# A change to a kernel

A Trainium2 kernel in raw Bass. Each change is traced through the code before it is run; then its result is given, and at the end why.

## The inputs

From the reference program:

~~~python
kernel_name = 'mk_decoder_postln_d1_seqx_r2_44c2c3'
~~~

The reference program's inputs, by name, type and shape:

~~~text
x: float32 [2, 1024, 512]
ctx_1024: float32 [2, 2048, 512]
L0_attn_Wq: float32 [512, 512]
L0_attn_bq: float32 [512]
L0_attn_Wk: float32 [512, 512]
L0_attn_bk: float32 [512]
L0_attn_Wv: float32 [512, 512]
L0_attn_bv: float32 [512]
L0_attn_Wo: float32 [512, 512]
L0_attn_bo: float32 [512]
L0_xattn_wq: float32 [512, 512]
L0_xattn_wk: float32 [512, 512]
L0_xattn_wv: float32 [512, 512]
L0_xattn_wo: float32 [512, 512]
L0_xattn_bo: float32 [512]
L0_ffn_router_w: float32 [512, 8]
L0_ffn_router_b: float32 [8]
L0_ffn_w1: float32 [8, 512, 1024]
L0_ffn_b1: float32 [8, 1024]
L0_ffn_w2: float32 [8, 1024, 512]
L0_ffn_b2: float32 [8, 512]
~~~

## The kernel

This version passes the check below. Parts that the changes do not touch are left out, as marked.

~~~python
# ... lines 1 to 3 stand in the diff
from concourse import mybir
F32 = mybir.dt.float32
F32R = mybir.dt.float32r
I32 = mybir.dt.int32
U32 = mybir.dt.uint32
ALU = mybir.AluOpType
ACT = mybir.ActivationFunctionType
AX = mybir.AxisListType
P = 128
B, T, M, D = 2, 1024, 2048, 512
H, DH = 16, 32
HG = P // DH
NG = H // HG
NC = D // P
NT = T // P
NTOK = B * T
MT = M // P
HALF = 512
NH = T // HALF
HT = NT // NH
MCH = M // HALF
# ... lines 25 to 27 left out
NS = CAP // P
SLOTS = E * CAP
TABLES = 4
SCALE = float(DH) ** -0.5
EPS = 1e-5
STK = 3 * DH
SHIFT = 2
RSQRT_MAGIC = 0x5F3759DF
PASSES = 3
PIECE = HALF // 8
PIECES = HALF // PIECE
# ... lines 39 to 44 stand in the diff
EO = 3
class Semaphore:
    def __init__(self, sem):
        self.sem, self.value = sem, 0
class Signal:
    def __init__(self, on, by=1):
        self.on, self.sem, self.by, self.at = on, on.sem, by, {}
# ... lines 52 to 54 left out
    def __getitem__(self, key):
        return self.sem, self.at[key if isinstance(key, tuple) else (key,)]
# ... lines 57 to 61 left out
    def wait_ge(self, sem, value):
        if self.seen.get(id(sem), 0) < value:
            self.seen[id(sem)] = value
            self.engine.wait_ge(sem, value)
class Steps:
    def __init__(self, engine, sem):
        self.engine, self.sem, self.value = engine, sem, 0
# ... lines 69 to 81 left out
def program(nc, t):
    ctx = ExitStack()
    with ctx:
        def signal(name, by=1):
            return Signal(Semaphore(ctx.enter_context(nc.semaphore(name))), by)
        def signals(name, n, by=1):
            return [signal(f"{name}{i}", by) for i in range(n)]
# ... lines 89 to 96 left out
        zero_row_parts = nc.dram_tensor("zero_row_parts", (SHIFT, M), F32).ap()
# ... lines 98 to 103 left out
        def bank(i):
            return pairs[i // 2][:, i % 2, :]
# ... lines 106 to 120 left out
        max4 = sb("max4", [P, NT, HG, MCH])
        top = sb("top", [P, NT, HG])
        max_parts = sb("max_parts", [P, NT, SHIFT, HG])
# ... lines 124 to 127 left out
        k_stack, q_stack = [put("k_stack0", [P, HG, M], F32R)], [put("q_stack0", [P, HG, T], F32R)]
        v_grp = put("v_grp", [P, MT, P])
        probs = [[put(f"probs_{name}{i}", [P, HG, HALF]) for i in range(n)] for name, n in (("sum", 3), ("add", 3))]
        shift_rows = put("shift_rows", [SHIFT * HG, HALF], F32R)
# ... lines 132 to 149 left out
        before = put("before", [P, HT + 1, E])
# ... lines 151 to 177 left out
        den = put("den", [P, H])
# ... lines 179 to 201 left out
        b2s = [put(f"b2s{i}", [P, D]) for i in range(2)]
        yf = Shelf(nc, loop_base)("y_final", [P, B * NT, D])
# ... lines 204 to 210 stand in the diff
        scratch_init = signal("scratch_init", (TABLES + 2) * 16)
        x_first, wk_first = signals("x_first", NC, 16), signals("wk_first", NC, 16)
# ... lines 213 to 231 left out
        x1_turned, x1_t_done = signal("x1_turned"), signal("x1_t_done")
        xq_summed, ctx_k_summed = signal("xq_summed"), signal("ctx_k_summed")
# ... lines 234 to 242 stand in the diff
        top_hi, shift_copied = signals_on("shift_parts", 2)
        shift_turned = signal("shift_turned")
        scored, exp_done = signal("scored"), signal("exp_done")
        num_summed, num_copied = signal("num_summed"), signal("num_copied")
        pair_added, divided, top_lo = signals_on("pool_done", 3)
        last_pair_added = signal("last_pair_added")
        den_summed, den_copied = signal("den_summed"), signal("den_copied")
# ... lines 250 to 272 left out
        signals_of = {
# ... lines 274 to 292 left out
            "store_x1": lambda b, h: (x1_biased, x1_out[h]),
            "turn_x1": lambda b, h, k: (x1_turned, x1_t_done),
# ... lines 295 to 319 stand in the diff
            "x2": lambda b, h, k: (x2_done,),
            "store_x2": lambda b, h: (x2_out[h],),
# ... lines 322 to 353 left out
        bank_of, held_before, holder = {}, {}, {}
        part_slot, part_before, part_last = {}, {}, [None, None]
        gates = {}
        def do(stage, *key, ring=None):
            unit = (stage, *key)
            if ring is not None:
                take_bank(unit, ring.next())
            if stage in SHARED:
                s = len(part_slot) % 2
                part_slot[unit], part_before[unit], part_last[s] = s, part_last[s], unit
            plan.append(unit)
            for x in signals_of[stage](*key) if stage in signals_of else ():
                x.expect(unit if stage in SHARED and x in (part_hi, part_lo, *part_out) else key)
        def take_bank(unit, i):
            bank_of[unit], held_before[unit], holder[i] = i, holder.get(i), unit
# ... lines 369 to 374 left out
            def next(self):
                self.turn += 1
                return self.banks[(self.turn - 1) % len(self.banks)]
        def emptied(unit):
            return emptied_by[unit[0]][unit if unit[0] in SHARED else unit[1:]]
        def together(main, beside, beside_units, first, last):
            done = 0
            for i, _ in enumerate(main):
                while done < min(beside_units, beside_units * (i + 1 - first) // (last - first)):
                    next(beside, None)
                    done += 1
            for _ in beside:
                pass
        main_bank, side_bank = Ring(0, 1, 2, 3), Ring(4, 5, 6, 7)
# ... lines 389 to 468 left out
        def context(b):
            for mc in range(MCH):
                m = chunk_of(b, mc)
                load_chunk(m + 2)
                for u in range(NG):
                    i = main_bank.next()
                    take_bank(("ctx_k", b, mc, u), i)
                    do("ctx_k_first", b, mc, u)
                    yield
                    do("ctx_k", b, mc, u)
                    yield
                    i = main_bank.next()
                    take_bank(("ctx_v", b, mc, u), i)
                    do("ctx_v_first", b, mc, u)
                    yield
                    do("ctx_v", b, mc, u)
                    split_chunk(m + 1, u)
                    yield
# ... lines 487 to 523 stand in the diff
        def fetch_rows(b, h):
            do("fetch_rows", b, h)
            yield
# ... lines 527 to 557 left out
        def side():
            while sides:
                try:
                    next(sides[0])
                    return
                except StopIteration:
# ... lines 564 to 572 stand in the diff
                if g == NG - 1:
# ... lines 574 to 583 stand in the diff
            for _, job, key in due:
# ... lines 585 to 598 stand in the diff
        do("load_bias")
# ... lines 600 to 613 left out
        for _ in linear_attention_sums(0):
            pass
        together(linear_attention_sums(1), attention_rows(0), ROW_UNITS, 0, SUM_UNITS)
        together(context(0), attention_rows(1), ROW_UNITS, 0, CONTEXT_UNITS - 2 * NG)
# ... lines 618 to 713 stand in the diff
        do("fetch_b1")
        while sides:
            side()
        gates["tail"] = [x.now() for x in (divided, xo_summed, xo_added, x2_done, x2_t_done, logits_done, logits_summed,
# ... lines 718 to 770 left out
        def tile_of(n):
            return slice(n * P, (n + 1) * P)
# ... lines 773 to 780 left out
            return wk_first[c][c] if name == "k" else w_in[name][name]
# ... lines 782 to 795 stand in the diff
            pe = Waits(nc.tensor)
            def free_bank(*unit):
                if held_before[unit]:
                    pe.wait_ge(*emptied(held_before[unit]))
                return bank(bank_of[unit])
            def accumulate(out, operands, start=True, stop=True):
                for n, (lhsT, rhs) in enumerate(operands):
                    done = nc.tensor.matmul(out, lhsT, rhs, start=start and n == 0,
                                            stop=stop and n == len(operands) - 1)
                return done
# ... lines 806 to 876 left out
            def ctx_v_first(b, mc, u):
                out = free_bank("ctx_v", b, mc, u)
                terms = ctx_v_terms(b, mc, u)
                accumulate(out, terms[:len(terms) // 2], stop=False)
            def ctx_v(b, mc, u):
# ... lines 882 to 949 stand in the diff
            def turn_x2(b, h, k):
                out = free_bank("turn_x2", b, h, k)
# ... lines 952 to 969 left out
            def up(e, f):
                first = bank_of["up", e, f] // 2
# ... lines 972 to 1002 left out
        def _(_eng):
# ... lines 1004 to 1095 left out
            def rsqrt_of_variances(n, first=0):
                cols = slice(first, first + n)
# ... lines 1098 to 1113 left out
            def split_part(stage, *key):
                unit = (stage, *key)
                hi, lo = out_parts[part_slot[unit]]
# ... lines 1117 to 1141 stand in the diff
            def rows(b, h, k, last):
                row = y_nat[h][:, k, :]
                dve.wait_ge(*xo_summed[b, h, k, last])
                dve.wait_ge(*y_in[h][b, h])
                V.tensor_tensor(row, bank(bank_of["rows", b, h, k, last]), row, ALU.add).then_inc(xo_added.sem, 1)
                if last:
                    if k == 0 and (b or h):
                        dve.wait_ge(*x2_done[b, h - 1, HT - 1] if h else x2_done[b - 1, NH - 1, HT - 1])
# ... lines 1150 to 1287 left out
        def _(_eng):
# ... lines 1289 to 1326 left out
            def split_part(summed, unit):
# ... lines 1328 to 1331 left out
                S.activation(out_parts[s][0][:, :], bank(bank_of[unit]), ACT.Copy).then_inc(part_hi.sem, 1)
# ... lines 1333 to 1336 left out
            def ctx_v(b, mc, u):
                s = u % 2
                act.wait_ge(*ctx_v_summed[b, mc, u])
                act.wait_ge(*queries_done[B * NH - 1, NG - 1])
                if b or mc or u >= 2:
# ... lines 1342 to 1384 stand in the diff
                act.wait_ge(*shift_ready[b, h])
                S.activation(row, row, ACT.Identity, bias=neg_shift[:, k:k + 1], scale=rs_y[:, k:k + 1]) \
                    .then_inc(x2_done.sem, 1)
            def turn_x2(b, h, k):
# ... lines 1389 to 1391 left out
                S.activation(x2_t[k % 2][:, :, :].rearrange("p c n -> p (c n)"), bank(bank_of["turn_x2", b, h, k]),
                             ACT.Copy).then_inc(x2_t_done.sem, 1)
            def route_exp(b, h):
                act.wait_ge(*logits_shifted[b, h])
                S.activation(ex8[:, :, :], lg[:, :, :], ACT.Exp).then_inc(router_exp.sem, 1)
# ... lines 1397 to 1413 left out
            def up(e, f):
                first = bank_of["up", e, f] // 2
# ... lines 1416 to 1425 left out
            def final(q):
                Q4 = B * NT // 4
                first = q % 2 * Q4
                act.wait_ge(*final_shift[q])
                for n in range(Q4):
                    row = yf[:, q * Q4 + n, :]
                    done = S.activation(row, row, ACT.Identity, bias=neg_shift[:, first + n:first + n + 1],
                                        scale=rs_y[:, first + n:first + n + 1])
# ... lines 1434 to 1450 left out
        def _(_eng):
            pool, G = Waits(nc.gpsimd), nc.gpsimd
            def load_consts():
                for tile, src in ((identity, t["identity"]), (same_head, t["same_head"]), (head_of, t["head_of"]),
# ... lines 1455 to 1457 left out
                    G.dma_start(tile[:, :], src).then_inc(const_in.sem, 16)
                G.dma_start(router_bias[:, :], t["L0_ffn_router_b"].partition_broadcast(P)).then_inc(const_in.sem, 16)
                G.dma_start(router_w[:, :, :], t["L0_ffn_router_w"].rearrange("(c p) e -> p c e", p=P)) \
                    .then_inc(const_in.sem, 16)
                for rows_of_table in slot_tables:
                    G.dma_start(rows_of_table, t["table_init"]).then_inc(scratch_init.sem, 16)
                G.dma_start(x2_rows[NTOK:, :], t["zeros"]).then_inc(scratch_init.sem, 16)
                G.dma_start(y_rows[NTOK:, :], t["zeros"]).then_inc(scratch_init.sem, 16)
# ... lines 1466 to 1468 left out
            def fetch_x(b, h):
                pool.wait_ge(*x_in[h][b, h])
                pool.wait_ge(*bias_in[()])
# ... lines 1472 to 1497 stand in the diff
                                num_c[:, tile_of(k)], den_c[:, tile_of(k)], ALU.mult).then_inc(divided.sem, 1)
# ... lines 1499 to 1508 left out
            def gather(e, i):
# ... lines 1510 to 1514 left out
                turn = e * NS + i
# ... lines 1516 to 1518 left out
            def down(e, i):
                turn = e * NS + i
# ... lines 1521 to 1534 left out
        def _(_eng):
            sp, Q = Waits(nc.sync), nc.sync
# ... lines 1537 to 1548 left out
            def load_weight(name):
                src, tile = {"v": ("wv_t", w_raw["v"]), "q": ("wq_t", w_raw["q"]), "o": ("wo_t", wo),
# ... lines 1551 to 1574 left out
            def store_x1(b, h):
                first = b * T + h * HALF
                sp.wait_ge(*x1_biased[b, h])
                Q.dma_start(x1_rows[first:first + HALF, :].rearrange("(n p) d -> p n d", p=P), x_nat[h][:, :, :]) \
                    .then_inc(x1_out[h].sem, 16)
            def store_parts(unit, dest):
                s = part_slot[unit]
                sp.wait_ge(*part_lo[unit])
                for part, tile in enumerate(out_parts[s]):
                    Q.dma_start(dest[:, part], tile[:, :].bitcast(F32)).then_inc(part_out[s].sem, 16)
            def xq(b, h, g):
                store_parts(("xq", b, h, g), q_parts[b, g * HG:(g + 1) * HG, :, :, h * HALF:(h + 1) * HALF])
            def ctx_k(b, mc, u):
                store_parts(("ctx_k", b, mc, u), k_parts[b, u * HG:(u + 1) * HG, :, :, mc * HALF:(mc + 1) * HALF])
            def ctx_v(b, mc, u):
                s = u % 2
# ... lines 1591 to 1631 stand in the diff
                if b:
                    sp.wait_ge(*x2_out[h][b - 1, h])
                    sp.wait_ge(*x2_turned[b - 1, h, HT - 1])
                first = (b * NT + h * HT) * P
                Q.dma_start(y_nat[h][:, :, :], x1_rows[first:first + HT * P, :].rearrange("(n p) d -> p n d", p=P)) \
                    .then_inc(y_in[h].sem, 16)
            def store_x2(b, h):
                first = (b * NT + h * HT) * P
                sp.wait_ge(*x2_done[b, h, HT - 1])
# ... lines 1641 to 1643 left out
            def fetch_w1(e):
                if e:
                    sp.wait_ge(*w1_split[e - 1, NC - 1])
                Q.dma_start(w1_raw[:, :, :], t["L0_ffn_w1"][e].rearrange("(c p) f -> p c f", p=P)).then_inc(w1_in.sem, 16)
# ... lines 1648 to 1715 left out
~~~

## The check

Each version is built for the chip and then run in the instruction-level simulator with its race detector on. The run must end, and the outputs must be finite and agree with the reference within bounds. A version can fail by a data race, a semaphore race, a deadlock, NaN or inf, wrong values, a read of memory that it has not written, or a refusal by the build. The simulator fills memory that was never written with NaN and refuses most reads of bytes that still belong to an earlier tile. The race detector takes semaphore waits and drains, with what follows from them, as order. Queue order serves between TensorE's matmuls and transposes, except in the row-tile case below; on another engine it does not order a compute instruction's write after an earlier compute instruction's read, whatever the distance. It also counts as data races, when nothing orders them, two engines on one PSUM bank and 32-partition quadrant, reads included; two matmuls from different row tiles of one tiling mode into one bank and quadrant; and two Pool instructions in which different Q7 cores both read or both write the same 16 partitions, the cores being counted from each operand's start partition. A wait on an engine's compute instruction covers its earlier compute instructions. Most reads of SBUF or PSUM bytes last written under another tensor's name are refused, padding included.

## Change 1, to the kernel above

~~~diff
--- before.py
+++ after.py
@@ -1,3 +1,4 @@
+import itertools
 import numpy as np
 from contextlib import ExitStack
 import concourse.bass as bass
@@ -39,6 +40,8 @@
 SHARE = P // PIECE
 SHIFT_BLOCKS = 2
 VQ = 4
+PLACES = 4
+MAXIMA_AHEAD = 24
 VT = MT // VQ
 HC = CAP // 2
 NUM, DEN = 6, 7
@@ -204,7 +207,14 @@
         chunks = [t["x_t"][b][:, h * HALF:(h + 1) * HALF] for b in range(B) for h in range(NH)] + \
                  [t["ctx_t"][b][:, c * HALF:(c + 1) * HALF] for b in range(B) for c in range(MCH)]
         groups = [(b, g) for b in range(B) for g in range(NG)]
-        steps = [(h, mt) for h in range(NH) for mt in range(MT)]
+        turns = [(n, h) for n in range(NG) for h in range(NH)] + \
+                [(n, h) for h in range(NH) for n in range(NG, B * NG)]
+        turn_of = {key: turn for turn, key in enumerate(turns)}
+        stays = [n for i, (n, _) in enumerate(turns) if not i or turns[i - 1][0] != n]
+        stay_of = list(itertools.accumulate(int(i > 0 and turns[i - 1][0] != n) for i, (n, _) in enumerate(turns)))
+        last_of = {stay: turn for turn, stay in enumerate(stay_of)}
+        first_of = {stay: last_of[stay - 1] + 1 if stay else 0 for stay in last_of}
+        LAST = len(turns) - 1
         def chunk_of(b, mc):
             return B * NH + b * MCH + mc
         const_in = signal("const_in", 12 * 16)
@@ -234,9 +244,9 @@
         part_hi, part_lo = signal("part_hi"), signal("part_lo")
         ctx_v_summed, ctx_v_copied = signal("ctx_v_summed"), signal("ctx_v_copied")
         k_in = [signals(f"k_in{i}_", MCH, 32) for i in range(2)]
-        q_in = [signals(f"q_in{i}_", NH, 48) for i in range(2)]
+        q_in = signals("q_in", PLACES, 48)
         v_in = signals("v_in", VQ, 16)
-        shift_in = [signals(f"shift_in{i}_", NH, 32) for i in range(2)]
+        shift_in = signals("shift_in", PLACES, 32)
         ones_in, xwo_in, y_in = signals("ones_in", 2, 64), signal("xwo_in", 16), signals("y_in", NH, 16)
         max_scored, max_taken = signal("max_scored"), signal("max_taken")
         top_taken, inverted = signals_on("tops_inverses", 2)
@@ -295,25 +305,25 @@
             "xq": lambda b, h, g: (xq_summed, part_hi, part_lo, part_out[part_slot["xq", b, h, g]]),
             "ctx_k": lambda b, mc, u: (ctx_k_summed, part_hi, part_lo, part_out[part_slot["ctx_k", b, mc, u]]),
             "ctx_v": lambda b, mc, u: (ctx_v_summed, ctx_v_copied, v_out[u % 2]),
-            "load_k": lambda n, c: (k_in[n % 2][c],),
-            "load_q": lambda n, h: (q_in[n % 2][h],),
-            "load_v": lambda n, c: (v_in[c],),
-            "one_rows": lambda n: (ones_in[n],),
+            "load_k": lambda stay, c: (k_in[stay % 2][c],),
+            "load_q": lambda t: (q_in[t % PLACES],),
+            "load_v": lambda stay, c: (v_in[c],),
+            "one_rows": lambda i: (ones_in[i],),
             "load_xwo": lambda: (xwo_in,),
             "zero_counts": lambda: (counts_zero,),
-            "max": lambda n, mc, nt, j: (max_scored, max_taken),
-            "shift_high": lambda n, h: (top_taken, top_hi),
-            "shift_low": lambda n, h: (top_lo,),
-            "shift": lambda n, h: (shift_turned, shift_copied),
-            "load_shift": lambda n, h: (shift_in[n % 2][h],),
-            "score": lambda n, s, j: (scored, exp_done),
-            "num": lambda n, s: (num_summed,),
-            "copy_num": lambda n, h: (num_copied,),
-            "add_pair": lambda n, s: (last_pair_added if n == len(groups) - 1 else pair_added,),
-            "den": lambda n, s: (den_summed,),
-            "copy_den": lambda n, h: (den_copied,),
-            "invert": lambda n, h, q: (inverted,),
-            "divide": lambda n, h, k: (divided,),
+            "max": lambda t, mc, k, j: (max_scored, max_taken),
+            "shift_high": lambda t: (top_taken, top_hi),
+            "shift_low": lambda t: (top_lo,),
+            "shift": lambda t: (shift_turned, shift_copied),
+            "load_shift": lambda t: (shift_in[t % PLACES],),
+            "score": lambda t, s, j: (scored, exp_done),
+            "num": lambda t, s: (num_summed,),
+            "copy_num": lambda t: (num_copied,),
+            "add_pair": lambda t, s: (last_pair_added if t == LAST else pair_added,),
+            "den": lambda t, s: (den_summed,),
+            "copy_den": lambda t: (den_copied,),
+            "invert": lambda t, q: (inverted,),
+            "divide": lambda t, k: (divided,),
             "fetch_rows": lambda b, h: (y_in[h],),
             "rows": lambda b, h, k, last: (xo_summed, xo_added),
             "row_shift": lambda b, h: (shift_ready,),
@@ -487,37 +497,42 @@
         CONTEXT_UNITS = MCH * 4 * NG
         next_score_bank, next_s_bank = Ring(0, 1, 2), Ring(3, 4, 5)
         MAX_UNITS = MCH * HT * HG
-        def prepare(n, h, ring):
+        max_bank = side_bank
+        def maxima_of(t):
             for mc in range(MCH):
-                for nt in range(h * HT, (h + 1) * HT):
+                for k in range(HT):
                     for j in range(HG):
-                        do("max", n, mc, nt, j, ring=ring)
+                        do("max", t, mc, k, j, ring=max_bank)
+                        if (mc, k, j) == (MCH - 1, HT - 1, HG - 1):
+                            do("shift_high", t)
                         yield
-            do("shift_high", n, h)
-        def shift_low(n, h):
-            do("shift_low", n, h)
-        def shift(n, h, ring):
-            do("shift", n, h, ring=ring)
-            do("load_shift", n, h)
-        def load_k(n, c):
-            if n < len(groups) and c < MCH:
-                do("load_k", n, c)
-        def load_q(n, h):
-            if n < len(groups):
-                do("load_q", n, h)
-        def load_v(n, c):
-            if n < len(groups):
-                do("load_v", n, c)
-        def first_group():
-            for i, _ in enumerate(prepare(0, 0, side_bank)):
+        def shift_low(t):
+            do("shift_low", t)
+        def shift(t, ring):
+            do("shift", t, ring=ring)
+            do("load_shift", t)
+        def load_k(stay, c):
+            if stay < len(stays):
+                do("load_k", stay, c)
+        def load_q(t):
+            if t < len(turns):
+                do("load_q", t)
+        def load_v(stay, c):
+            if stay < len(stays):
+                do("load_v", stay, c)
+        second_turn = maxima_of(1)
+        def first_maxima():
+            for i, _ in enumerate(maxima_of(0)):
                 if i % (HT * HG) == HG:
-                    load_k(0, 1 + i // (HT * HG))
+                    if i // (HT * HG) + 1 < MCH:
+                        load_k(0, 1 + i // (HT * HG))
                 yield
-            for i, _ in enumerate(prepare(0, 1, side_bank)):
-                if i == 4 * SHIFT_BLOCKS:
-                    shift_low(0, 0)
-                if i == 8 * SHIFT_BLOCKS:
-                    shift(0, 0, side_bank)
+            for i in range(MAXIMA_AHEAD):
+                next(second_turn)
+                if i == 4:
+                    shift_low(0)
+                if i == 12:
+                    shift(0, side_bank)
                     for c in range(VQ):
                         load_v(0, c)
                 yield
@@ -564,9 +579,10 @@
                     sides.pop(0)
         divisions, pending, later = [], [], []
         clock = 0
-        def divide(n, h, k):
+        def divide(t, k):
+            n, h = turns[t]
             b, g = groups[n]
-            do("divide", n, h, k)
+            do("divide", t, k)
             if k == HT - 1:
                 if g == NG - 2:
                     sides.append(project_rows(b, h, 0))
@@ -574,10 +590,10 @@
                     sides.append(rows_of(b, h))
         def invert(pieces, delay):
             for _ in range(min(pieces, len(divisions))):
-                n, h, q = divisions.pop(0)
-                do("invert", n, h, q)
+                t, q = divisions.pop(0)
+                do("invert", t, q)
                 if q % SHARE == SHARE - 1:
-                    later.append((clock + delay, divide, (n, h, q // SHARE)))
+                    later.append((clock + delay, divide, (t, q // SHARE)))
         def postponed(until):
             due = [job for job in later if job[0] <= until]
             later[:] = [job for job in later if job[0] > until]
@@ -585,14 +601,13 @@
                 job(*key)
         def denominators(until):
             while pending and pending[0][0] <= until:
-                _, n, s = pending.pop(0)
-                h, mt = steps[s]
-                if mt == 1:
-                    take_bank(("den", n, h), DEN)
-                do("den", n, s)
-                if mt == MT - 1:
-                    do("copy_den", n, h)
-                    divisions.extend((n, h, q) for q in range(PIECES))
+                _, t, s = pending.pop(0)
+                if s == 1:
+                    take_bank(("den", t), DEN)
+                do("den", t, s)
+                if s == MT - 1:
+                    do("copy_den", t)
+                    divisions.extend((t, q) for q in range(PIECES))
         do("load_consts")
         for c in range(NC):
             do("load_first", c)
@@ -618,96 +633,92 @@
         first_part = (*part_out, *v_out, *x1_out, ones_out, xq_summed, ctx_k_summed, ctx_v_summed, part_hi, part_lo,
                       ctx_v_copied, x_biased)
         gate("loads", *first_part)
-        load_q(0, 0)
+        load_q(0)
         load_k(0, 0)
-        load_q(0, 1)
+        load_q(1)
         do("one_rows", 0)
         attention_end = [x.now() for x in first_part]
-        together(context(1), first_group(), NH * MAX_UNITS + 1, 3 * NG, CONTEXT_UNITS - 2)
+        together(context(1), first_maxima(), MAX_UNITS + MAXIMA_AHEAD + 1, 3 * NG, CONTEXT_UNITS - 2)
         gates["loop"] = attention_end
         plan.append(("gate_loop", "loop"))
         context_end = [x.now() for x in (*part_out, *v_out, ctx_k_summed, ctx_v_summed, part_hi, part_lo, ctx_v_copied,
                                          max_taken, shift_copied)]
-        def loads_after_scores(n, s):
-            h, mt = steps[s]
-            if h == NH - 1 and mt % HT == HT - 1:
-                load_k(n + 2, mt // HT)
-            if mt == MT - 1:
-                load_q(n + 2, h)
+        def loads_after_scores(t, s):
+            stay = stay_of[t]
+            if t == last_of[stay] and s % HT == HT - 1:
+                load_k(stay + 2, s // HT)
+            if s == MT - 1:
+                load_q(t + PLACES)
         def second_stack():
             gates["second"] = context_end
             plan.append(("gate_second", "second"))
-            for half in range(NH):
-                load_q(1, half)
+            do("one_rows", 1)
+            load_q(2)
             for c in range(MCH):
                 load_k(1, c)
-            do("one_rows", 1)
+            load_q(3)
             do("load_xwo")
             do("zero_counts")
-        def plan_shift(n, h):
-            later.append((clock + 1, shift_low, (n, h)))
-            later.append((clock + SHIFT_BLOCKS, shift, (n, h, next_s_bank)))
-        plan_shift(0, 1)
+        def maxima_after():
+            yield from ((1, i) for i, _ in enumerate(second_turn, MAXIMA_AHEAD))
+            for t in range(2, len(turns)):
+                yield from ((t, i) for i, _ in enumerate(maxima_of(t)))
         for s in range(2):
             for j in range(HG):
                 do("score", 0, s, j, ring=next_score_bank)
         second_stack()
-        for n, (b, g) in enumerate(groups):
-            last_group = n == len(groups) - 1
-            for s in range(0, len(steps), 2):
-                h, mt = steps[s]
-                if mt == 0:
-                    ahead, taken = prepare(n + 1, h, next_s_bank), 0
-                first = 4 if n == 0 and h == 0 else 0
-                following = (n, s + 2) if s + 2 < len(steps) else (n + 1, 0)
-                due = 0 if last_group else max(0, MAX_UNITS * (mt + 2 - first) // (MT - first)) - taken
-                def maxima(count):
-                    nonlocal due, taken
-                    for _ in range(min(count, due)):
-                        next(ahead)
-                        due, taken = due - 1, taken + 1
+        max_bank = next_s_bank
+        maxima_ahead = maxima_after()
+        def maxima(count):
+            for _ in range(count):
+                t, i = next(maxima_ahead, (None, None))
+                if i == MAX_UNITS - 1:
+                    later.append((clock + 1, shift_low, (t,)))
+                    later.append((clock + 2, shift, (t, next_s_bank)))
+        for turn, (n, h) in enumerate(turns):
+            b, g = groups[n]
+            stay = stay_of[turn]
+            for s in range(0, MT, 2):
+                following = (turn, s + 2) if s + 2 < MT else (turn + 1, 0)
                 def scores(units):
                     for u in units:
-                        if following[0] < len(groups):
+                        if following[0] < len(turns):
                             do("score", following[0], following[1] + u // HG, u % HG, ring=next_score_bank)
-                maxima(max(2, due - 6))
+                maxima(2)
                 scores((0, 1))
                 for u in range(2, 2 * HG):
                     maxima(1)
                     scores((u,))
-                if following[0] < len(groups):
+                if following[0] < len(turns):
                     loads_after_scores(following[0], following[1] + 1)
-                if mt == 0:
-                    take_bank(("num", n, h), NUM)
-                do("num", n, s)
-                do("num", n, s + 1)
-                if mt == MT - 2:
-                    do("copy_num", n, h)
-                if h == NH - 1 and (mt + 2) % VT == 0:
-                    load_v(n + 1, mt // VT)
+                if s == 0:
+                    take_bank(("num", turn), NUM)
+                do("num", turn, s)
+                do("num", turn, s + 1)
+                if s == MT - 2:
+                    do("copy_num", turn)
+                if turn == last_of[stay] and (s + 2) % VT == 0:
+                    load_v(stay + 1, s // VT)
                 denominators(clock)
                 postponed(clock)
-                if mt == MT - 2 and not last_group:
-                    for _ in ahead:
-                        pass
-                    plan_shift(n + 1, h)
-                if not (last_group and s == len(steps) - 2):
-                    do("add_pair", n, s + 1)
-                pending.append((clock + 1, n, s + 1))
-                invert(8 if last_group else 2, 0 if last_group else 1)
-                if last_group:
-                    postponed(clock)
-                for _ in range(6 if last_group else 1):
+                if not (turn == LAST and s == MT - 2):
+                    do("add_pair", turn, s + 1)
+                pending.append((clock + 1, turn, s + 1))
+                invert(2, 1)
+                side()
+                if turn >= LAST - 2:
                     side()
-                if g == NG - 2 and mt == 2:
+                if g == NG - 2 and s == 2:
                     sides.append(fetch_rows(b, h))
                 clock += 1
         denominators(clock)
         loop_end = (scored, num_summed, den_summed, exp_done, num_copied, den_copied, pair_added, last_pair_added,
                     max_taken, shift_copied, max_scored)
         gates["experts"] = [x.now() for x in loop_end]
-        invert(len(divisions), 0)
-        postponed(clock)
+        while divisions:
+            invert(SHARE, 0)
+            postponed(clock)
+        postponed(clock + 1)
         plan.append(("gate_sp", "experts"))
         do("fetch_w1", 0)
         do("fetch_w2", 0)
@@ -782,14 +793,19 @@
         def weight_free(name):
             last = B * NH - 1
             return {"ck": keys_summed, "cv": values_summed}[name][last, HT - 1]
-        def tiles_of(h):
-            return slice(h * HT, (h + 1) * HT)
-        def probs_of(n, s):
+        def tiles_of(t):
+            return slice(t % 2 * HT, (t % 2 + 1) * HT)
+        def queries_of(t, rows_=slice(0, STK + SHIFT)):
+            place = t % PLACES
+            return q_stack[place // 2][rows_, :, place % 2 * HALF:(place % 2 + 1) * HALF]
+        def keys_of(t):
+            return k_stack[stay_of[t] % 2]
+        def probs_of(t, s):
             tiles = probs[s % 2]
-            return tiles[(n * len(steps) + s) // 2 % len(tiles)]
-        def probs_before(n, s):
-            turn = n * len(steps) + s - 2 * len(probs[s % 2])
-            return divmod(turn, len(steps)) if turn >= 0 else None
+            return tiles[(t * MT + s) // 2 % len(tiles)]
+        def probs_before(t, s):
+            earlier_step = t * MT + s - 2 * len(probs[s % 2])
+            return divmod(earlier_step, MT) if earlier_step >= 0 else None
         block = ctx.enter_context(nc.Block())
         @block.tensor
         def _(_eng):
@@ -882,68 +898,67 @@
                 terms = ctx_v_terms(b, mc, u)
                 accumulate(bank(bank_of["ctx_v", b, mc, u]), terms[len(terms) // 2:], start=False) \
                     .then_inc(ctx_v_summed.sem, 1)
-            def max_scores(n, mc, nt, j):
-                out = free_bank("max", n, mc, nt, j)
-                pe.wait_ge(*k_in[n % 2][mc][n, mc])
-                pe.wait_ge(*q_in[n % 2][nt // HT][n, nt // HT])
-                if mc == 0 and j == 0:
-                    pe.wait_ge(*ones_in[n % 2][n % 2])
-                nc.tensor.matmul(out, q_stack[n % 2][0:STK + SHIFT, j, tile_of(nt)],
-                                 k_stack[n % 2][0:STK + SHIFT, j, mc * HALF:(mc + 1) * HALF], start=True, stop=True) \
+            def max_scores(t, mc, k, j):
+                stay = stay_of[t]
+                out = free_bank("max", t, mc, k, j)
+                if j == 0 and k == 0:
+                    pe.wait_ge(*k_in[stay % 2][mc][stay, mc])
+                    pe.wait_ge(*q_in[t % PLACES][t])
+                    pe.wait_ge(*ones_in[stay % 2][stay % 2])
+                nc.tensor.matmul(out, queries_of(t)[:, j, tile_of(k)],
+                                 keys_of(t)[0:STK + SHIFT, j, mc * HALF:(mc + 1) * HALF], start=True, stop=True) \
                     .then_inc(max_scored.sem, 1)
-            def shift(n, h):
-                out = free_bank("shift", n, h)
-                pe.wait_ge(*top_hi[n, h])
-                pe.wait_ge(*top_lo[n, h])
+            def shift(t):
+                out = free_bank("shift", t)
+                pe.wait_ge(*top_hi[t])
+                pe.wait_ge(*top_lo[t])
                 for q in range(HT):
                     done = nc.tensor.matmul(out[0:SHIFT * HG, tile_of(q)],
-                                            max_parts[:, h * HT + q, :, :].rearrange("p l j -> p (l j)"),
+                                            max_parts[:, tiles_of(t), :, :][:, q].rearrange("p l j -> p (l j)"),
                                             identity[:, :], start=True, stop=True)
                 done.then_inc(shift_turned.sem, 1)
-            def score(n, s, j):
-                h, mt = steps[s]
-                out = free_bank("score", n, s, j)
+            def score(t, s, j):
+                stay = stay_of[t]
+                out = free_bank("score", t, s, j)
                 if j == 0:
-                    pe.wait_ge(*k_in[n % 2][mt * P // HALF][n, mt * P // HALF])
-                    pe.wait_ge(*q_in[n % 2][h][n, h])
-                    pe.wait_ge(*shift_in[n % 2][h][n, h])
-                    pe.wait_ge(*ones_in[n % 2][n % 2])
-                nc.tensor.matmul(out, k_stack[n % 2][0:STK + SHIFT, j, tile_of(mt)],
-                                 q_stack[n % 2][0:STK + SHIFT, j, h * HALF:(h + 1) * HALF], start=True, stop=True) \
-                    .then_inc(scored.sem, 1)
-            def numerators(n, s):
-                h, mt = steps[s]
-                pe.wait_ge(*exp_done[n, s, HG - 1])
-                if h == 0 and mt % VT == 0:
-                    pe.wait_ge(*v_in[mt // VT][n, mt // VT])
-                if mt == 0:
-                    free_bank("num", n, h)
+                    pe.wait_ge(*k_in[stay % 2][s // HT][stay, s // HT])
+                    pe.wait_ge(*q_in[t % PLACES][t])
+                    pe.wait_ge(*shift_in[t % PLACES][t])
+                    pe.wait_ge(*ones_in[stay % 2][stay % 2])
+                nc.tensor.matmul(out, keys_of(t)[0:STK + SHIFT, j, tile_of(s)], queries_of(t)[:, j, :],
+                                 start=True, stop=True).then_inc(scored.sem, 1)
+            def numerators(t, s):
+                stay = stay_of[t]
+                pe.wait_ge(*exp_done[t, s, HG - 1])
+                if t == first_of[stay] and s % VT == 0:
+                    pe.wait_ge(*v_in[s // VT][stay, s // VT])
+                if s == 0:
+                    free_bank("num", t)
                 for j in range(HG):
                     done = nc.tensor.matmul(bank(NUM)[j * DH:(j + 1) * DH, :],
-                                            v_grp[:, mt, j * DH:(j + 1) * DH], probs_of(n, s)[:, j, :],
-                                            start=mt == 0, stop=mt == MT - 1)
+                                            v_grp[:, s, j * DH:(j + 1) * DH], probs_of(t, s)[:, j, :],
+                                            start=s == 0, stop=s == MT - 1)
                 done.then_inc(num_summed.sem, 1)
-            def denominators_of(n, s):
-                h, mt = steps[s]
-                if mt == 1:
-                    free_bank("den", n, h)
-                tiles = [probs_of(n, s - 1)]
-                if n == len(groups) - 1 and s == len(steps) - 1:
-                    tiles.append(probs_of(n, s))
-                elif n == len(groups) - 1:
-                    pe.wait_ge(*last_pair_added[n, s])
+            def denominators_of(t, s):
+                if s == 1:
+                    free_bank("den", t)
+                tiles = [probs_of(t, s - 1)]
+                if t == LAST and s == MT - 1:
+                    tiles.append(probs_of(t, s))
+                elif t == LAST:
+                    pe.wait_ge(*last_pair_added[t, s])
                 else:
-                    pe.wait_ge(*pair_added[n, s])
+                    pe.wait_ge(*pair_added[t, s])
                 for tile in tiles:
                     for j in range(HG):
                         done = nc.tensor.matmul(bank(DEN)[j * DH:(j + 1) * DH, :], ones[:, 0:DH], tile[:, j, :],
-                                                start=mt == 1, stop=mt == MT - 1 and tile is tiles[-1])
+                                                start=s == 1, stop=s == MT - 1 and tile is tiles[-1])
                 done.then_inc(den_summed.sem, 1)
             def rows(b, h, k, last):
                 out = free_bank("rows", b, h, k, last)
                 gs = [NG - 1] if last else list(range(NG - 1))
                 for g in gs:
-                    pe.wait_ge(*divided[b * NG + g, h, k])
+                    pe.wait_ge(*divided[turn_of[b * NG + g, h], k])
                 pe.wait_ge(*xwo_in[()])
                 accumulate(out, [(heads_t[:, g, tile_of(h * HT + k)], xwo[:, g, :]) for g in gs]) \
                     .then_inc(xo_summed.sem, 1)
@@ -1117,25 +1132,25 @@
                 dve.wait_ge(*part_hi[unit])
                 V.tensor_tensor(lo[:, :], bank(bank_of[unit]), hi[:, :].bitcast(F32), ALU.subtract) \
                     .then_inc(part_lo.sem, 1)
-            def take_max(n, mc, nt, j):
-                dve.wait_ge(*max_scored[n, mc, nt, j])
-                V.reduce_max(max4[:, nt, j, mc:mc + 1], bank(bank_of["max", n, mc, nt, j]), AX.X) \
+            def take_max(t, mc, k, j):
+                dve.wait_ge(*max_scored[t, mc, k, j])
+                V.reduce_max(max4[:, tiles_of(t), :, :][:, k, j, mc:mc + 1], bank(bank_of["max", t, mc, k, j]), AX.X) \
                     .then_inc(max_taken.sem, 1)
-            def shift_high(n, h):
-                tiles = tiles_of(h)
-                if n:
-                    dve.wait_ge(*top_lo[n - 1, h])
-                dve.wait_ge(*max_taken[n, MCH - 1, (h + 1) * HT - 1, HG - 1])
-                V.tensor_reduce(top[:, tiles, :], max4[:, tiles, :, :], AX.X, ALU.max).then_inc(top_taken.sem, 1)
-            def add_pair(n, s):
-                if n == len(groups) - 1:
-                    a, b = probs_of(n, s - 1), probs_of(n, s)
-                    dve.wait_ge(*exp_done[n, s, HG - 1])
-                    dve.wait_ge(*num_summed[n, s - 1])
+            def shift_high(t):
+                if t >= 2:
+                    dve.wait_ge(*top_lo[t - 2])
+                dve.wait_ge(*max_taken[t, MCH - 1, HT - 1, HG - 1])
+                V.tensor_reduce(top[:, tiles_of(t), :], max4[:, tiles_of(t), :, :], AX.X, ALU.max) \
+                    .then_inc(top_taken.sem, 1)
+            def add_pair(t, s):
+                if t == LAST:
+                    a, b = probs_of(t, s - 1), probs_of(t, s)
+                    dve.wait_ge(*exp_done[t, s, HG - 1])
+                    dve.wait_ge(*num_summed[t, s - 1])
                     V.tensor_tensor(a[:, :, :], a[:, :, :], b[:, :, :], ALU.add).then_inc(last_pair_added.sem, 1)
-            def invert(n, h, q):
+            def invert(t, q):
                 cols = slice(q * PIECE, (q + 1) * PIECE)
-                dve.wait_ge(*den_copied[n, h])
+                dve.wait_ge(*den_copied[t])
                 V.reciprocal(den_c[:, cols], den_c[:, cols]).then_inc(inverted.sem, 1)
             def zero_counts():
                 V.memset(before[:, :, :], 0.0).then_inc(counts_zero.sem, 1)
@@ -1342,43 +1357,40 @@
                     turn = (b * MCH + mc) * NG + u - 2
                     act.wait_ge(*v_out[s][turn // (MCH * NG), turn // NG % MCH, turn % NG])
                 S.activation(pre[s][:, :], bank(bank_of["ctx_v", b, mc, u]), ACT.Copy).then_inc(ctx_v_copied.sem, 1)
-            def shift_high(n, h):
-                tiles = tiles_of(h)
-                act.wait_ge(*top_taken[n, h])
-                if n:
-                    act.wait_ge(*shift_turned[n - 1, h])
-                S.activation(max_parts[:, tiles, 0, :].bitcast(F32R), top[:, tiles, :], ACT.Copy).then_inc(top_hi.sem, 1)
-            def shift(n, h):
-                act.wait_ge(*shift_turned[n, h])
-                if n or h:
-                    n0, h0 = (n, 0) if h else (n - 1, NH - 1)
-                    act.wait_ge(*shift_in[n0 % 2][h0][n0, h0])
-                S.activation(shift_rows[:, :], bank(bank_of["shift", n, h])[0:SHIFT * HG, :], ACT.Copy, scale=-1.0) \
+            def shift_high(t):
+                act.wait_ge(*top_taken[t])
+                if t >= 2:
+                    act.wait_ge(*shift_turned[t - 2])
+                S.activation(max_parts[:, tiles_of(t), 0, :].bitcast(F32R), top[:, tiles_of(t), :], ACT.Copy) \
+                    .then_inc(top_hi.sem, 1)
+            def shift(t):
+                act.wait_ge(*shift_turned[t])
+                if t:
+                    act.wait_ge(*shift_in[(t - 1) % PLACES][t - 1])
+                S.activation(shift_rows[:, :], bank(bank_of["shift", t])[0:SHIFT * HG, :], ACT.Copy, scale=-1.0) \
                     .then_inc(shift_copied.sem, 1)
-            def score(n, s, j):
-                act.wait_ge(*scored[n, s, j])
-                if j == 0 and probs_before(n, s):
-                    n0, s0 = probs_before(n, s)
-                    act.wait_ge(*num_summed[n0, s0])
+            def score(t, s, j):
+                act.wait_ge(*scored[t, s, j])
+                if j == 0 and probs_before(t, s):
+                    t0, s0 = probs_before(t, s)
+                    act.wait_ge(*num_summed[t0, s0])
                     if s0 % 2 == 0:
-                        act.wait_ge(*den_summed[n0, s0 + 1])
-                    elif n0 == len(groups) - 1:
-                        act.wait_ge(*last_pair_added[n0, s0])
+                        act.wait_ge(*den_summed[t0, s0 + 1])
+                    elif t0 == LAST:
+                        act.wait_ge(*last_pair_added[t0, s0])
                     else:
-                        act.wait_ge(*pair_added[n0, s0])
-                S.activation(probs_of(n, s)[:, j, :], bank(bank_of["score", n, s, j]), ACT.Exp, scale=SCALE) \
+                        act.wait_ge(*pair_added[t0, s0])
+                S.activation(probs_of(t, s)[:, j, :], bank(bank_of["score", t, s, j]), ACT.Exp, scale=SCALE) \
                     .then_inc(exp_done.sem, 1)
-            def divided_before(n, h):
-                return divided[n, h - 1, HT - 1] if h else divided[n - 1, NH - 1, HT - 1]
-            def copy_num(n, h):
-                act.wait_ge(*num_summed[n, (h + 1) * MT - 1])
-                if n or h:
-                    act.wait_ge(*divided_before(n, h))
+            def copy_num(t):
+                act.wait_ge(*num_summed[t, MT - 1])
+                if t:
+                    act.wait_ge(*divided[t - 1, HT - 1])
                 S.activation(num_c[:, :], bank(NUM), ACT.Copy).then_inc(num_copied.sem, 1)
-            def copy_den(n, h):
-                act.wait_ge(*den_summed[n, (h + 1) * MT - 1])
-                if n or h:
-                    act.wait_ge(*divided_before(n, h))
+            def copy_den(t):
+                act.wait_ge(*den_summed[t, MT - 1])
+                if t:
+                    act.wait_ge(*divided[t - 1, HT - 1])
                 S.activation(den_c[:, :], bank(DEN), ACT.Copy).then_inc(den_copied.sem, 1)
             def x2(b, h, k):
                 row = y_nat[h][:, k, :]
@@ -1472,26 +1484,29 @@
                 for k in range(HT):
                     G.tensor_tensor(x_nat[h][:, k, :], x_nat[h][:, k, :], bias_rows["o"][:, :], ALU.add) \
                         .then_inc(x_biased.sem, 1)
-            def add_pair(n, s):
-                if n < len(groups) - 1:
-                    a, b = probs_of(n, s - 1), probs_of(n, s)
-                    pool.wait_ge(*exp_done[n, s, HG - 1])
-                    pool.wait_ge(*num_summed[n, s - 1])
-                    G.tensor_tensor(a[:, :, :], a[:, :, :], b[:, :, :], ALU.add).then_inc(pair_added.sem, 1)
+            def add_pair(t, s):
+                if t < LAST:
+                    a, b = probs_of(t, s - 1), probs_of(t, s)
+                    pool.wait_ge(*exp_done[t, s, HG - 1])
+                    pool.wait_ge(*num_summed[t, s - 1])
+                    for j in range(HG):
+                        done = G.tensor_tensor(a[:, j, :], a[:, j, :], b[:, j, :], ALU.add)
+                    done.then_inc(pair_added.sem, 1)
             def store_x1(b, h):
                 pool.wait_ge(*x1_turned[b, h, HT - 1])
                 for k in range(HT):
                     G.tensor_tensor(x_nat[h][:, k, :], x_nat[h][:, k, :], bias_rows["xo"][:, :], ALU.add) \
                         .then_inc(x1_biased.sem, 1)
-            def shift_low(n, h):
-                tiles = tiles_of(h)
-                pool.wait_ge(*top_hi[n, h])
+            def shift_low(t):
+                tiles = tiles_of(t)
+                pool.wait_ge(*top_hi[t])
                 G.tensor_tensor(max_parts[:, tiles, 1, :], top[:, tiles, :], max_parts[:, tiles, 0, :], ALU.subtract) \
                     .then_inc(top_lo.sem, 1)
-            def divide(n, h, k):
+            def divide(t, k):
+                n, h = turns[t]
                 b, g = groups[n]
-                pool.wait_ge(*num_copied[n, h])
-                pool.wait_ge(*inverted[n, h, (k + 1) * SHARE - 1])
+                pool.wait_ge(*num_copied[t])
+                pool.wait_ge(*inverted[t, (k + 1) * SHARE - 1])
                 if k == 0 and b:
                     pool.wait_ge(*xo_summed[b - 1, h, HT - 1, int(g == NG - 1)])
                 G.tensor_tensor(heads_t[:, g, h * HALF + k * P:h * HALF + (k + 1) * P],
@@ -1591,41 +1606,41 @@
                 sp.wait_ge(*ctx_v_copied[b, mc, u])
                 Q.dma_start(v_rows[b, :, :, mc * HT + u, :].rearrange("g p e -> p g e"),
                             pre[s][:, :].rearrange("p (g e) -> p g e", g=NG)).then_inc(v_out[s].sem, 16)
-            def load_k(n, c):
-                b, g = groups[n]
+            def load_k(stay, c):
+                b, g = groups[stays[stay]]
                 src = k_parts[b, g * HG:(g + 1) * HG, :, :, c * HALF:(c + 1) * HALF]
-                dst = k_stack[n % 2][:, :, c * HALF:(c + 1) * HALF].bitcast(F32)
-                if n >= 2:
-                    sp.wait_ge(*scored[n - 2, MT + (c + 1) * HT - 1, HG - 1])
-                Q.dma_start(dst[0:2 * DH], src.rearrange("j l r m -> (l r) j m")).then_inc(k_in[n % 2][c].sem, 16)
-                Q.dma_start(dst[2 * DH:STK], src[:, 0].rearrange("j r m -> r j m")).then_inc(k_in[n % 2][c].sem, 16)
-            def load_q(n, h):
+                dst = k_stack[stay % 2][:, :, c * HALF:(c + 1) * HALF].bitcast(F32)
+                if stay >= 2:
+                    sp.wait_ge(*scored[last_of[stay - 2], (c + 1) * HT - 1, HG - 1])
+                Q.dma_start(dst[0:2 * DH], src.rearrange("j l r m -> (l r) j m")).then_inc(k_in[stay % 2][c].sem, 16)
+                Q.dma_start(dst[2 * DH:STK], src[:, 0].rearrange("j r m -> r j m")).then_inc(k_in[stay % 2][c].sem, 16)
+            def load_q(t):
+                n, h = turns[t]
                 b, g = groups[n]
                 src = q_parts[b, g * HG:(g + 1) * HG, :, :, h * HALF:(h + 1) * HALF]
-                dst = q_stack[n % 2][:, :, h * HALF:(h + 1) * HALF].bitcast(F32)
-                if n >= 2:
-                    sp.wait_ge(*scored[n - 2, (h + 1) * MT - 1, HG - 1])
-                Q.dma_start(dst[0:DH], src[:, 0].rearrange("j r m -> r j m")).then_inc(q_in[n % 2][h].sem, 16)
-                Q.dma_start(dst[DH:STK], src.rearrange("j l r m -> (l r) j m")).then_inc(q_in[n % 2][h].sem, 16)
-                Q.dma_start(dst[STK:STK + SHIFT], zero_row_parts.rearrange("r (j m) -> r j m", j=HG)) \
-                    .then_inc(q_in[n % 2][h].sem, 16)
-            def load_v(n, c):
-                b, g = groups[n]
-                if n:
-                    sp.wait_ge(*num_summed[n - 1, MT + (c + 1) * VT - 1])
+                landed = q_in[t % PLACES].sem
+                if t >= PLACES:
+                    sp.wait_ge(*scored[t - PLACES, MT - 1, HG - 1])
+                for rows_, part in ((slice(0, DH), src[:, 0].rearrange("j r m -> r j m")),
+                                    (slice(DH, STK), src.rearrange("j l r m -> (l r) j m")),
+                                    (slice(STK, STK + SHIFT), zero_row_parts.rearrange("r (j m) -> r j m", j=HG))):
+                    Q.dma_start(queries_of(t, rows_).bitcast(F32), part).then_inc(landed, 16)
+            def load_v(stay, c):
+                b, g = groups[stays[stay]]
+                if stay:
+                    sp.wait_ge(*num_summed[last_of[stay - 1], (c + 1) * VT - 1])
                 tiles = slice(c * VT, (c + 1) * VT)
                 Q.dma_start(v_grp[:, tiles, :], v_rows[b, g][:, tiles, :]).then_inc(v_in[c].sem, 16)
             def one_rows(n):
                 for j in range(HG):
                     Q.dma_start(k_stack[n][STK:STK + SHIFT, j, :].bitcast(F32), one_row_parts).then_inc(ones_in[n].sem, 16)
-            def load_shift(n, h):
-                cols = slice(h * HALF, (h + 1) * HALF)
-                sp.wait_ge(*shift_copied[n, h])
-                sp.wait_ge(*max_taken[n, MCH - 1, (h + 1) * HT - 1, HG - 1])
+            def load_shift(t):
+                sp.wait_ge(*shift_copied[t])
+                sp.wait_ge(*max_taken[t, MCH - 1, HT - 1, HG - 1])
                 for part in range(SHIFT):
-                    Q.dma_start(q_stack[n % 2][STK + part:STK + part + 1, :, cols].bitcast(F32),
+                    Q.dma_start(queries_of(t, slice(STK + part, STK + part + 1)).bitcast(F32),
                                 shift_rows[part * HG:(part + 1) * HG, :].bitcast(F32)) \
-                        .then_inc(shift_in[n % 2][h].sem, 16)
+                        .then_inc(shift_in[t % PLACES].sem, 16)
             def load_xwo():
                 Q.dma_start(xwo[:, :, :], t["xwo_t"].rearrange("(c p) n -> p c n", p=P)).then_inc(xwo_in.sem, 16)
             def fetch_rows(b, h):
~~~

### Trace

1. Hunks in order.
- Import `itertools`; constants `PLACES = 4`, `MAXIMA_AHEAD = 24`.
- `turns`, `turn_of`, `stays`, `stay_of`, `last_of`, `first_of`, `LAST` replace `steps`.
- `q_in` and `shift_in` become four semaphores each; the signal lambdas take a turn or a stay.
- `maxima_of`, `first_maxima` and the loaders: banks 4..7 first, then 3..5.
- `divide`, `invert`, `denominators` and the main loop: keys and pacing.
- `tiles_of`, `queries_of`, `keys_of`, `probs_of`, `probs_before`: slices of `max4`, `top`, `max_parts`, `q_stack`, `k_stack`, `probs`.
- TensorE, DVE, ACT, Pool and SP bodies: waits re-keyed; Pool `add_pair` is cut in four.

2. Tables. NG=4, NH=2, B=2 give 16 turns: 0..7 are (0,0),(0,1)..(3,1); 8..11 are (4..7,0); 12..15 are (4..7,1). `stay_of` is 0,0,1,1,2,2,3,3,4..11, so there are 12 stays. `last_of[0]`=1, `last_of[4]`=8, `first_of[4]`=8, LAST=15. `groups[stays[8]]` is group 4 again, as turn 12 needs.

3. Maxima pace. A turn has 8 iterations of 2+6=8 maxima, 64 in all, which equals MAX_UNITS. Turn 1 starts at 24, so turn T runs units 24..63 of T+1 in iterations 0..4 and units 0..23 of T+2 in iterations 5..7. Unit 63 also plans `shift_high`; `shift_low` falls due in iteration 5 and `shift` with `load_shift` in iteration 6. Score (T+1,0) comes in iteration 7, after them. In turn 14 the generator ends and `next` returns its default. In `first_maxima`, i=4, 20, 36 load chunks 1..3 ahead of units 16, 32, 48, and i=52 is excluded by the `< MCH` test.

4. Can maxima need keys whose load waits on a later score? Worst case is one turn per stay: T=8, maxima of turn 10, stay 6, on stay 4's buffer. `load_k(6,0)` waits `scored[8,3,3]` and `load_k(6,1)` waits `scored[8,7,3]`. Iteration 5 (s=10) takes mc=0 and iteration 7 takes mc=1, while scores through 11 are already queued before iteration 5. The remaining chunks come due in turn 9. Stay 5 follows 3 the same way: turn 7 iteration 5 needs a load queued after score (7,3). No cycle. In the other direction, the load overwrites keys that max matmuls of turn 8 read; those precede score (8,0) on TensorE, and matmuls complete in program order.

5. Queries. Place t%4: 0,1 in `q_stack[0]`, 2,3 in `q_stack[1]`. `load_q(0)` and `load_q(1)` touch only the first stack; 2 and 3 follow `gate_second`. `load_q(t)` waits `scored[t-4,15,3]`, after every read of that place. Turn 4's load is planned in turn 0 and its maxima start in turn 2. The zero rows 96..97 are replaced by `load_shift` only after `max_taken[t, MCH-1, HT-1, HG-1]`, so maxima see zeros. The window is 512 wide and `tile_of(k)`, k 0..3, stays inside. Each place's next load is behind a scored wait that itself follows the `q_in` wait, so two loads never fill one count.

6. `max4` half t%2: `take_max(t)` writes what `shift_high(t-2)` read, both on DVE, where queue order does not serve. Is there a chain? `shift(t-2)` on TensorE waits `top_hi[t-2]`, ACT had waited `top_taken[t-2]`, and max(t) follows that shift (turn t-3 iteration 6 against turn t-2 iteration 5). DVE waits `max_scored[t,...]`. Ordered; for t=2, shift(0) sits in `first_maxima`, earlier still.

7. `top`: DVE waits `top_lo[t-2]`, and Pool had waited `top_hi[t-2]`. `max_parts`: ACT waits `shift_turned[t-2]`, and Pool's low half follows through `top_hi[t]`. `shift_rows`: ACT waits `shift_in` of t-1. All three close.

8. Probabilities. Tile index (16t+s)//2 % 3 is the old numbering by global step; `probs_before` goes back 6 steps. Exp (t,s+2) waits `den_summed[t,s-3]`, planned one iteration earlier. For t=15, s=0, the predecessor is (14,10) and uses `pair_added`-side signals; t0==LAST picks `last_pair_added`. At (15,15) no pair is added; the denominator takes both tiles, and TensorE already waited for exp (15,15) in `numerators`.

9. Pool `add_pair`: four adds on disjoint `j`, SBUF only, same partitions and cores; one increment on the last covers the earlier ones, and `by` stays 1. Shapes are [128,512].

10. Values. V loads: `last_of` turn, s=2,6,10,14 give c=0..3 and wait `num_summed` at 3,7,11,15, just queued. TensorE waits `v_in` at the stay's first turn; the second turn reads the same V.

11. Division. `copy_den(t)` is planned in iteration 0 of t+1; inverts take iterations 0..3 and divides 1..4. `copy_num(t+1)` in iteration 7 waits `divided[t,3]`: present. Tail: 8 pieces, two per pass at delay 0, so four divides; `postponed(clock + 1)` clears any rest.

12. `heads_t`. Does Pool wait on a projection planned too late? The first eight turns keep their order. Divides of (4,0) in turn 9 need `xo_summed[0,0,3,0]`, as before. The divide of (7,0) comes in turn 12 and needs `xo_summed[0,0,3,1]`, about three turns earlier than before. `rows_of(0,0)` is queued in turn 7 iteration 4, leaving about 36 side calls. The body of `rows_of` is left out, but its last rows must precede the normalisation. Likely safe. Rows read `divided[turn_of[...], k]`, all planned before the side job is queued.

13. Side order for b=1 is now fetch, project, rows for h=0, then for h=1. `fetch_rows(1,1)` waits x2 signals of (0,1), which are ahead in the FIFO. The second DVE add on a row follows the first through bank reuse: `free_bank` for the later rows waits `max_taken` or `xo_added`, both on DVE and behind the first add, and DVE then waits `xo_summed`. With three or four banks and four rows this covers each k.

14. Names and operands. `t` as a parameter shadows the input dict only in bodies that do not index it. `max_bank` is a closure of `program`, reassigned before the loop. `[:, q]` on a sliced AP matches existing partial indexing such as `src[:, 0]`. `num` and `den` bank keys `(t,)` match `num_copied` and `den_copied`. Semaphore count for `q_in` and `shift_in` is unchanged at 8. SBUF does not grow.

15. Weighing. No fault was found on the printed lines. The riskiest accesses are the early key reload for one-turn stays, closed by `scored[last_of[stay - 2], (c + 1) * HT - 1, HG - 1]`, and the earlier Pool wait on `xo_summed`, which rests on the omitted side jobs. The forecast is a pass, with deadlock the main alternative.

Verdict before the run: it passes the check (chance of passing: 82 in 100).

### Result

The version passed the check.

## Why change 1 passed

A near version deadlocked:

~~~text
DeadlockException: Deadlock detected!
simulate(): machine quiescent with 66 timeline(s) still parked — deadlock:
  core 0 I-12542: parked on SemWait { wait: SyncWait { sync_type: semaphore, id: 178, ant_name: Some("max_scored"), wait_mode: sem_ge_imm, wait_value: Some(98), wait_reg: None }, receive_overhead_ns: 7 }
  core 0 I-16406: parked on SemWait { wait: SyncWait { sync_type: semaphore, id: 183, ant_name: Some("scored"), wait_mode: sem_ge_imm, wait_value: Some(17), wait_reg: None }, receive_overhead_ns: 8 }
[cut]
~~~

From that version to this one:

~~~diff
--- before.py
+++ after.py
@@ -498,9 +498,10 @@
         next_score_bank, next_s_bank = Ring(0, 1, 2), Ring(3, 4, 5)
         MAX_UNITS = MCH * HT * HG
-        def maxima_of(t, ring):
+        max_bank = side_bank
+        def maxima_of(t):
             for mc in range(MCH):
                 for k in range(HT):
                     for j in range(HG):
-                        do("max", t, mc, k, j, ring=ring)
+                        do("max", t, mc, k, j, ring=max_bank)
                         if (mc, k, j) == (MCH - 1, HT - 1, HG - 1):
                             do("shift_high", t)
@@ -520,7 +521,7 @@
             if stay < len(stays):
                 do("load_v", stay, c)
-        second_turn = maxima_of(1, side_bank)
+        second_turn = maxima_of(1)
         def first_maxima():
-            for i, _ in enumerate(maxima_of(0, side_bank)):
+            for i, _ in enumerate(maxima_of(0)):
                 if i % (HT * HG) == HG:
                     if i // (HT * HG) + 1 < MCH:
@@ -662,9 +663,10 @@
             yield from ((1, i) for i, _ in enumerate(second_turn, MAXIMA_AHEAD))
             for t in range(2, len(turns)):
-                yield from ((t, i) for i, _ in enumerate(maxima_of(t, next_s_bank)))
+                yield from ((t, i) for i, _ in enumerate(maxima_of(t)))
         for s in range(2):
             for j in range(HG):
                 do("score", 0, s, j, ring=next_score_bank)
         second_stack()
+        max_bank = next_s_bank
         maxima_ahead = maxima_after()
         def maxima(count):
~~~

The easiest place to break is the bank ring of turn 1's maxima. `second_turn` runs 24 units beside `context(1)` on `side_bank`, banks 4 to 7. Its other 40 units run in the main loop, where `NUM, DEN = 6, 7` are accumulators.

`do("max", t, mc, k, j, ring=max_bank)` looks the ring up at each unit, and `max_bank = next_s_bank` stands before the loop. The resumed generator therefore takes banks 3 to 5.

The near version bound the ring at `maxima_of(1, side_bank)`, so the resumed units still drew banks 6 and 7. Before the loop 64 + 24 = 88 maxima are planned, and iteration 0 adds 8, up to 96. After its maxima and scores, iteration 0 gives bank 6 to `("num", 0)`. Iteration 1 opens with maxima 97 and 98, then score 17, since 8 + 8 scores were planned before.

The message shows waits for `max_scored` 98 and `scored` 17. Likely maximum 98 drew bank 6. Its `free_bank` would then wait for that bank's emptying by `copy_num`, which needs `num_summed[t, MT - 1]`, and those matmuls stand later on TensorE. The rule comes from the code's bank bookkeeping; the message names the semaphores, not the bank.

On a chip. No chip run of this version is shown, and a pass in the simulator leaves that open.

The trace in hindsight. The forecast was right, but the deciding risk was barely treated. Step 1 notes "banks 4..7 first, then 3..5" and step 14 notes "reassigned before the loop", yet no step sets this against `NUM` and `DEN` in banks 6 and 7 or asks what the resumed maxima of turn 1 draw.

Step 8 is false where it says the predecessor (14,10) "uses `pair_added`-side signals". 10 is even, so the wait is `den_summed[14, 11]`; `last_pair_added` is not chosen there either.

Step 12 on the omitted body of `rows_of`, and step 13 on the omitted side jobs and their banks, rested on left-out lines. The pass settles in the simulator that the earlier wait on `xo_summed[0,0,3,1]` does not deadlock, and that no race was found on those rows.

To carry over. When a planning generator is started in one phase and resumed in the next, check which bank ring its later units draw from, and whether that ring includes banks that the next phase holds as long accumulators.
